# A change to a kernel

A Trainium2 kernel in raw Bass. Each change is traced through the code before it is run; then its result is given, and at the end why.

## The inputs

From the reference program:

~~~python
kernel_name = 'mk_gps_d1_gnn_r8_8e0326'
~~~

The reference program's inputs, by name, type and shape:

~~~text
x: float32 [384, 1024]
src: int32 [6528]
dst: int32 [6528]
edge_type_5: int32 [6528]
L0_gnn_edge_type_weights: float32 [4]
L0_gnn_wq: float32 [1024, 1024]
L0_gnn_bq: float32 [1024]
L0_gnn_wk: float32 [1024, 1024]
L0_gnn_bk: float32 [1024]
L0_gnn_wv: float32 [1024, 1024]
L0_gnn_bv: float32 [1024]
L0_gnn_wiq: float32 [1024, 1024]
L0_gnn_biq: float32 [1024]
L0_gnn_wik: float32 [1024, 1024]
L0_gnn_bik: float32 [1024]
L0_gnn_wiv: float32 [1024, 1024]
L0_gnn_biv: float32 [1024]
L0_gnn_wo: float32 [1024, 1024]
L0_gnn_bo: float32 [1024]
L0_mix_Wqkv: float32 [1024, 3072]
L0_mix_W1: float32 [64, 64]
L0_mix_b1: float32 [64]
L0_mix_W2: float32 [64, 1]
L0_mix_b2: float32 [1]
L0_mix_Wout: float32 [1024, 1024]
L0_mix_bout: float32 [1024]
L0_ffn_q_node_w: float32 [15, 1024]
L0_ffn_q_node_b: float32 [15]
L0_ffn_q_w1: float32 [16, 1024, 64]
L0_ffn_q_b1: float32 [16, 64]
L0_ffn_q_w2: float32 [16, 64, 1024]
L0_ffn_q_b2: float32 [16, 1024]
L0_ffn_k_node_w: float32 [15, 1024]
L0_ffn_k_node_b: float32 [15]
L0_ffn_k_w1: float32 [16, 1024, 64]
L0_ffn_k_b1: float32 [16, 64]
L0_ffn_k_w2: float32 [16, 64, 1024]
L0_ffn_k_b2: float32 [16, 1024]
L0_ffn_v_node_w: float32 [15, 1024]
L0_ffn_v_node_b: float32 [15]
L0_ffn_v_w1: float32 [16, 1024, 64]
L0_ffn_v_b1: float32 [16, 64]
L0_ffn_v_w2: float32 [16, 64, 1024]
L0_ffn_v_b2: float32 [16, 1024]
~~~

## The kernel

This version passes the check below. Parts that the changes do not touch are left out, as marked.

~~~python
from contextlib import ExitStack
import concourse.bass as bass
from concourse import mybir
F32 = mybir.dt.float32
F32R = mybir.dt.float32r
BF16 = mybir.dt.bfloat16
I32 = mybir.dt.int32
ALU = mybir.AluOpType
ACT = mybir.ActivationFunctionType
AX_X = mybir.AxisListType.X
P = 128
N = 384
D = 1024
NT = N // P
KT = D // P
MB = 256
GROUPS = D // MB
DH = 64
# ... lines 19 to 21 left out
LEAVES = 16
# ... lines 23 to 29 left out
U_GNN = 6 * GROUPS
U_OUT = U_GNN + 3 * GROUPS
U_FFN = U_OUT + 2 * GROUPS
UNITS = U_FFN + 6 * GROUPS
U_SORT = U_FFN + GROUPS
# ... lines 35 to 46 stand in the diff
    return n % 2 if n < U_DEEP else (n - U_DEEP) % 4
def raw_turn(n):
# ... lines 49 to 68 left out
class Steps:
    def __init__(self, eng, sem):
        self.eng, self.sem, self.n, self.it, self.per = eng, sem, 0, None, 0
# ... lines 72 to 76 left out
    def done(self, ins):
        self.n += 1
        ins.then_inc(self.sem, 1)
        self.eng.wait_ge(self.sem, self.n if self.it is None else self.it * self.per + self.n)
# ... lines 81 to 84 left out
PAIRS = NT + GROUPS - 1
ROWS = PAIRS * P
K_FILLS = 2 * NT
FILL_AT, FILLINGS = U_K0 + 8, 2 * NT + 6 + 1
TILES = 2 * PAIRS + NT
BACK = PAIRS + 2
def tile_of_pair(i):
# ... lines 92 to 97 stand in the diff
T_GNN0 = 14 * GROUPS
def t_gnn(g, h, t):
# ... lines 100 to 125 left out
def program(nc, x, wstream, ecols, pp_in, table, w1m, w2m, bo, bout, nodes, leaf_b, xs, xsel, hs, ys, out):
    with ExitStack() as ctx:
        def sb(name, shape, dt):
            return ctx.enter_context(nc.sbuf_tensor(name, shape, dt))
        def region(name, kib, *layouts):
            made = []
            for layout in layouts:
                with ExitStack() as s:
                    made.append([s.enter_context(nc.sbuf_tensor(n, sh, dt)) for n, sh, dt in layout])
            sb(name, [P, int(kib * 256)], F32)
            return made
        def sem(name):
            return ctx.enter_context(nc.semaphore(name))
        ident = sb("ident", [P, P], F32)
        pp = sb("pp", [P, PP], F32)
        raw = sb("raw", [P, 2, KT * MB], F32)
        act3 = [P, KT, N]
        T_X, T_Q, T_K, T_V = 0, KT, 2 * KT, 3 * KT
        slots01, pad, tile8 = 2 * KT * MB, 1024, KT * N
        to_x, to_q, to_k, to_v = (slots01 + pad + i * tile8 for i in range(4))
# ... lines 146 to 152 stand in the diff
                [("hi_to_pad", [P, slots01], F32), ("w1_raw", [P, 3 * DH], F32), ("w1_hi", [P, 3 * DH], F32R),
                 ("w1_lo", [P, 3 * DH], F32R), ("row_e", [HG, N], F32)],
                [("hi_to_pad2", [P, slots01], F32), ("mask01", [P, 2, N], F32)],
                [("hi_to_v", [P, to_v], F32), ("mask0", [P, NT, N], F32), ("diag", [P, 2, P], F32)],
                [("hi_to_x2", [P, to_x], F32), ("oTm_hi", act3, F32R), ("oTg_hi", act3, F32R), ("y_acc", [P, NT, D], F32),
                 ("node_raw", [P, KT, 48], F32), ("node_hi", [P, KT, 48], F32R), ("node_lo", [P, KT, 48], F32R),
                 ("neg_leaf", [P, D], BF16), ("nsel", [P, N], BF16), ("h_tmp", [P, N], F32),
                 ("dec", [P, NT, 3, LEAVES], F32), ("lev1", [P, NT * 3, 2], F32), ("lev2", [P, NT * 3, 4], F32),
                 ("lev3", [P, NT * 3, 8], F32), ("sel", [P, NT * 3, LEAVES], F32),
# ... lines 162 to 176 stand in the diff
                [("lo_to_pad", [P, slots01], F32), ("hid", [P, 2, N], F32), ("w2bd", [P, 2, HG], F32),
                 ("eidx", [P, ET], I32), ("ew", [P, ET], F32)],
                [("lo_to_pad2", [P, slots01], F32), ("mask2", [P, N], F32), ("rinv", [P, NT, 2, DH], F32)],
                [("lo_to_v_half", [P, to_v + tile8 // 2], F32), ("ecol_i", [P, 3, ET], I32), ("ecol", [P, 3, ET], F32),
# ... lines 181 to 190 stand in the diff
        w4_hi_half, w4_lo_half = (a[:, :, :].rearrange("p a b -> p (a b)").rearrange("p (q m) -> p q m", m=512)
                                  for a in (w4_hi, w4_lo))
        w_hi, w_lo = ([a[:, s * KT:(s + 1) * KT, :] for s in range(4)] for a in (w4_hi, w4_lo))
        mask8 = [mask01[:, 0, :], mask01[:, 1, :], mask2[:, :]]
        (q_st, q_lo, k_st, v_st), (x1, b2_st, b1_st, b_raw) = region(
                "region_heads", 24,
                [("q_st", [P, 2, 2, N], F32R), ("q_lo", [P, 2, 2, N], F32R), ("k_st", [P, 2, 2, N], F32R),
                 ("v_st", [P, NT, HG, 2, DH], F32R)],
                [("x1", [P, NT, D], F32), ("b2_st", [P, D], F32R), ("b1_st", [P, D], F32R), ("b_raw", [LEAVES, D], F32)])
        b1_by_group = b1_st[:, :].rearrange("p (g m) -> p g m", m=MB)
        top, low16 = slice(0, LEAVES), slice(32, 32 + LEAVES)
        top_q, low_q = slice(DH, DH + LEAVES), slice(DH + 32, DH + 32 + LEAVES)
        lower_half, upper_half = slice(0, DH), slice(DH, P)
        v_hi, v_lo = v_st[:, :, :, 0, :], v_st[:, :, :, 1, :]
        (nat,), (o_acc,), (y_ring,), (out_sb,) = region(
            "region_nat", 12, [("nat", [P, NT, D], F32)], [("o_acc", act3, F32)],
            [("y_ring", [P, NT, D], F32)],
            [("out_sb", [P, NT, D], F32)])
        (x_sb,), (p_ring, pT_hi, pT_lo), (xT_hi, xT_lo, h_nat), (y_ring2,) = region(
            "region_x", 18, [("x_sb", [P, NT, D], F32)],
            [("p_ring", [P, PR, N], F32), ("pT_hi", [P, NT, N], F32R), ("pT_lo", [P, NT, N], F32R)],
            [("xT_hi", [P, 2, KT, P], F32R), ("xT_lo", [P, 2, KT, P], F32R), ("h_nat", [P, 2, MB], F32)],
            [("y_ring2", [P, NT, D], F32)])
# ... lines 214 to 227 left out
        s_bank = [bank(f"s_bank{i}") for i in range(3)]
        t_bank = [bank(f"t_bank{i}") for i in range(2)]
        o_bank = bank("o_bank")
# ... lines 231 to 263 left out
        bias_zeroed, nsel_ready = sem("bias_zeroed"), sem("nsel_ready")
        b_hi_ready, b_ready, b1_masked = sem("b_hi_ready"), sem("b_ready"), sem("b1_masked")
        route_set, counts_ready, counted, rows_ready = sem("route_set"), sem("counts_ready"), sem("counted"), sem("rows_ready")
        rows_filled, rows_out = sem("rows_filled"), sem("rows_out")
        xg_in, sel_in = [sem(f"xg_in{s}") for s in range(4)], [sem(f"sel_in{s}") for s in range(2)]
# ... lines 269 to 280 stand in the diff
        block = ctx.enter_context(nc.Block())
# ... lines 282 to 286 left out
        def _(sp):
# ... lines 288 to 291 left out
            for n in range(2, UNITS):
                if FILL_AT <= n < FILL_AT + 2 * NT:
                    f, part = divmod(n - FILL_AT, NT)
                    sp.dma_start(xs[f][part * MB:(part + 1) * MB, :], x[0:MB, :]).then_inc(rows_filled, 16)
                elif FILL_AT + 2 * NT <= n < FILL_AT + 2 * NT + 6:
                    f, half = divmod(n - FILL_AT - 2 * NT, 2)
                    sp.dma_start(xsel[f][half * N:(half + 1) * N, :], x[:, 0:LEAVES]).then_inc(rows_filled, 16)
# ... lines 299 to 316 left out
        def _(pool):
            own = Steps(pool, pool_step)
            def split_lo(n):
                pool.wait_ge(w_hi_ready, n + 1)
                to = w_slot(n)
                nc.gpsimd.tensor_tensor(flat(w_lo[to][:, :, :]), raws[raw_slot(n)], flat(w_hi[to][:, :, :]),
                                        ALU.subtract).then_inc(w_lo_pool, 1)
# ... lines 324 to 434 left out
            def bias_rows(k):
                pool.wait_ge(b_ready, k)
                pool.dma_start(b_raw[:, :], leaf_b[k]).then_inc(b_in, 16)
            def mask_b1(k):
                pool.wait_ge(b_in, 16 * (k + 1))
                own.done(nc.gpsimd.affine_select(out=b_raw[:, :], in_=b_raw[:, :], compare_op=ALU.is_ge, fill=-BIG,
                                                 base=0, pattern=[[1, D]], channel_multiplier=-DH))
                nc.gpsimd.affine_select(out=b_raw[:, :], in_=b_raw[:, :], compare_op=ALU.is_ge, fill=-BIG,
                                        base=DH - 1, pattern=[[-1, D]], channel_multiplier=DH).then_inc(b1_masked, 1)
            def rows_of(f, t):
                return bass.IndirectOffsetOnAxis(ap=row_of[:, NT * t + f:NT * t + f + 1], axis=0)
# ... lines 446 to 448 left out
            def load_pair(i):
# ... lines 450 to 452 left out
                pool.dma_start(xg[r % 4], xs[f][p * P:(p + 1) * P, :]).then_inc(xg_in[r % 4], 16)
            def load_sel(f):
                b = (1, 0, 0)[f]
                if f == 2:
                    pool.wait_ge(st_full, 2)
                pool.dma_start(sel_g[:, b, :, :], xsel[f].rearrange("(s p) l -> p s l", p=P)).then_inc(sel_in[b], 16)
            def store_pair(i):
# ... lines 460 to 462 left out
                pool.dma_start(ys[f][p * P:(p + 1) * P, :], y_at[i]).then_inc(y_out[i % NT], 16)
# ... lines 464 to 480 stand in the diff
            pool.wait_ge(ln_a, 2 * NT)
            pool.wait_ge(rows_filled, 16 * FILLINGS)
            def sort_rows(f):
                for t in range(NT):
                    nc.gpsimd.indirect_dma_start(xs[f - 1], rows_of(f, t), nat[:, t, :], None,
                                                 bounds_check=ROWS - 1, oob_is_err=False).then_inc(rows_out, 16)
            def sort_sel(f):
                for t in range(NT):
                    nc.gpsimd.indirect_dma_start(xsel[f], rows_of(f, t), sel[:, NT * t + f, :], None,
                                                 bounds_check=ROWS - 1, oob_is_err=False).then_inc(sel_out, 16)
            sort_rows(1)
            sort_sel(1)
            pool.wait_ge(rows_out, 16 * NT)
            load_pair(0)
            pool.wait_ge(sel_out, 16 * NT)
            load_sel(1)
            for i in range(1, 4):
                load_pair(i)
# ... lines 499 to 536 stand in the diff
            bring_back(1)
# ... lines 538 to 541 left out
        def _(act):
            own = Steps(act, act_step)
            act.dma_start(pp[:, :], pp_in).then_inc(small_in, 16)
            act.dma_start(ecol_i[:, :, :], ecols).then_inc(small_in, 16)
            def split_hi(n):
                s, to = raw_slot(n.base), w_slot(n.base)
                act.wait_ge(raw_in[s], 16 * raw_turn(n.base))
                if n.it is None and U_OUT + 6 <= n.base <= U_FFN:
                    act.wait_ge(wo_full, WO_END[n.base - U_OUT - 6])
# ... lines 551 to 817 left out
            nc.scalar.activation(h_tmp[0:48, :], s_bank[0][0:48, 0:N], ACT.Copy).then_inc(o_free, 1)
            def leaf_bias(k, to, hi_rows):
                act.wait_ge(b_in, 16 * (k + 1))
                if to is b1_st:
                    act.wait_ge(b1_masked, k // 3 + 1)
                nc.scalar.activation(to[hi_rows, :], b_raw[:, :], ACT.Copy).then_inc(b_hi_ready, 1)
            def take_tile(r):
                i = pair_of_tile(r)
                if i is not None and i >= 2:
                    act.wait_ge(h_full, i - 1)
# ... lines 828 to 863 stand in the diff
                if i >= NT:
# ... lines 865 to 887 stand in the diff
            take_hn(1)
            for f in range(2):
                i0, n0 = PAIRS * f, U_FIRST[f]
                for p in range(PAIRS):
                    if 0 < p < PAIRS - 1:
                        take_tile(tile_of_pair(i0 + p + 1))
                    if p + f == 1:
# ... lines 895 to 913 stand in the diff
                    for p in range(PAIRS):
# ... lines 915 to 917 left out
                            split_hi(Index(u0 + GROUPS + p - NT))
# ... lines 919 to 936 stand in the diff
                nc.scalar.activation(pf_ring[:, t, :], s_bank[q % 3][:, 0:N], ACT.Exp, bias=nbias[:, t:t + 1],
                                     scale=FFN_SCALE, accum_out=esum[:, t:t + 1]).then_inc(e_done, 1)
            def take_v(t):
                act.wait_ge(back_in[t], 32)
                nc.scalar.activation(vf_hi[:, t, :], y_ring[:, t, :], ACT.Copy).then_inc(vf_hi_ready, 1)
            def take_last(t):
                act.wait_ge(t_full, T_FFN0 + t + 1)
                nc.scalar.activation(pTf_hi[:, :, t * P:(t + 1) * P],
                                     t_bank[t % 2][:, 0:N].rearrange("p (m n) -> p m n", n=P),
                                     ACT.Copy).then_inc(t_hi, 1)
# ... lines 947 to 956 left out
        def _(dve):
# ... lines 958 to 961 left out
            def split_lo(n):
                to = w_slot(n.base)
                dve.wait_ge(w_hi_ready, n.value(1, 1))
                V.tensor_tensor(flat(w_lo[to][:, :, :]), raws[raw_slot(n.base)], flat(w_hi[to][:, :, :]), ALU.subtract) \
                 .then_inc(w_lo_ready, 1)
# ... lines 967 to 1337 left out
            def leaf_bias(k, to, hi_rows, lo_rows):
                dve.wait_ge(b_hi_ready, k + 1)
                V.tensor_tensor(to[lo_rows, :], b_raw[:, :], to[hi_rows, :], ALU.subtract).then_inc(b_ready, 1)
# ... lines 1341 to 1370 left out
            V.tensor_scalar(nsel[0:LEAVES, :], o_bank[0:LEAVES, 0:N], -1.0, 1.0, ALU.mult, ALU.add) \
             .then_inc(nsel_ready, 1)
            def take_tile(r):
                i = pair_of_tile(r)
# ... lines 1375 to 1388 stand in the diff
                V.tensor_tensor(hT_lo[:, p, :, :], o_bank[:, 0:MB].rearrange("p (c n) -> p c n", n=P), hT_hi[:, p, :, :],
                                ALU.subtract).then_inc(hT_ready, 1)
            def take_y(i):
                if i >= NT:
# ... lines 1393 to 1404 stand in the diff
            first_linear(1)
            leaf_bias(0, b1_st, top, low16)
# ... lines 1407 to 1415 left out
            for f in range(2):
                i0, n0 = PAIRS * f, U_FIRST[f]
                for p in range(PAIRS):
                    if 0 < p < PAIRS - 1:
# ... lines 1420 to 1436 stand in the diff
                        if p == 0:
# ... lines 1438 to 1458 stand in the diff
                own.done(V.reduce_max(nbias[:, t:t + 1], s_bank[q % 3][:, 0:N], AX_X))
                V.tensor_scalar(nbias[:, t:t + 1], nbias[:, t:t + 1], -FFN_SCALE, None, ALU.mult) \
                 .then_inc(e_in, 1)
            def take_v(t):
                dve.wait_ge(vf_hi_ready, t + 1)
                V.tensor_tensor(vf_lo[:, t, :], y_ring[:, t, :], vf_hi[:, t, :], ALU.subtract).then_inc(vf_ready, 1)
            def take_last(t):
                dve.wait_ge(t_hi, hi_turn(T_FFN0 + t) + 1)
                at = slice(t * P, (t + 1) * P)
                V.tensor_tensor(pTf_lo[:, :, at], t_bank[t % 2][:, 0:N].rearrange("p (m n) -> p m n", n=P),
                                pTf_hi[:, :, at], ALU.subtract).then_inc(t_free, 1)
# ... lines 1470 to 1486 left out
        def _(pe):
# ... lines 1488 to 1920 left out
            def pair_T(r, halves=(0, 1)):
                if 0 in halves:
                    pe.wait_ge(xg_in[r % 4], 16 * (r // 4 + 1))
                for j in halves:
                    if r:
                        pe.wait_ge(xT_ready, 2 * (r - 1) + j + 1)
                    for c in range(4):
                        k = 4 * j + c
# ... lines 1929 to 1942 stand in the diff
                n = Index(U_FFN + u)
                def leaf_mask(m, out, u=u):
                    if u == 0 and m == 0:
                        pe.wait_ge(nsel_ready, 1)
                    cols = slice(u * MB + m * P, u * MB + (m + 1) * P)
                    return mm(out, neg_leaf[:, cols], nsel[:, :], start=False, stop=True)
                def in_first(m, k):
                    if (u, m, k) == (1, 0, 1):
                        for i in range(2):
                            leaf_mask(i, t_bank[i][:, 0:N], u=0).then_inc(g_full, 1)
                    if (u, m, k) == (1, 0, 3):
                        count()
                    if (u, m, k) == (3, 0, 6):
# ... lines 1956 to 1966 stand in the diff
                group_of[0:1, 0:3 * PAIRS], engines=(mybir.EngineType.PE,), min_val=0, max_val=GROUPS - 1,
                skip_runtime_bounds_check_because="a count of three comparisons")
            def w_at(a, f, p, per, k):
                if p == 0:
# ... lines 1971 to 1983 stand in the diff
                    if c == 0:
                        taken(Index(OUT_FILL0))
                    for t in ((0, 1), (2,))[c]:
# ... lines 1987 to 2025 stand in the diff
                    unit_ready(Index(U_FIRST[f] + p))
                if i < 2:
                    taken(Index(OUT_FILL0 - 1 + i))
                else:
                    pe.wait_ge(h_ready, i - 1)
                out = g_bank[i % 2][:, 0:MB]
                for k in range(KT):
                    if k % 4 == 0:
                        pe.wait_ge(xT_ready, 2 * tile_of_pair(i) + k // 4 + 1)
                    hi, lo = (w_at(a, f + 1, p, KT, k) for a in (w4_hi, w4_lo))
                    mm(out, xT_hi[:, i % 2, k, :], hi, start=k == 0, stop=False)
                    mm(out, xT_lo[:, i % 2, k, :], hi, start=False, stop=False)
                    mm(out, xT_hi[:, i % 2, k, :], lo, start=False, stop=False)
                    between(k)
# ... lines 2040 to 2070 stand in the diff
                       start=False, stop=True).then_inc(y_full, 1)
                    between(half)
            for f in range(2):
                i0 = PAIRS * f
                for p in range(PAIRS):
                    def in_pair(k):
                        if k == 6 and p < PAIRS - 2:
# ... lines 2078 to 2101 stand in the diff
            def last_scores(t, between=None):
# ... lines 2103 to 2109 stand in the diff
                        last = mm(s_bank[q % 3][:, 0:N], a[:, k, c], b[:, k, :], start=k == 0 and a is qf_hi and b is kf_hi,
                                  stop=k == KT - 1 and a is qf_lo)
                    if between:
                        between(k)
                last.then_inc(s_full, 1)
            def last_T(t):
# ... lines 2116 to 2122 stand in the diff
                last.then_inc(t_full, 1)
            def in_scores(k):
# ... lines 2125 to 2130 left out
            for i in range(2 * NT):
                t, half = divmod(i, 2)
                c, cols = slice(t * P, (t + 1) * P), slice(half * 512, (half + 1) * 512)
                if i == 0:
                    pe.wait_ge(h_ready, 2 * PAIRS)
# ... lines 2136 to 2145 left out
def kernel(**inputs):
# ... lines 2147 to 2149 left out
    def arr(name):
        return np.asarray(inputs[name])
# ... lines 2152 to 2165 left out
    first = {f: units(arr(f"L0_ffn_{f}_w1").transpose(1, 0, 2).reshape(D, D)) for f in "qkv"}
    second = {f: leaf_rows(arr(f"L0_ffn_{f}_w2").reshape(D, D)) for f in "qkv"}
# ... lines 2168 to 2172 left out
    for u, w in enumerate(list(t["wq"]) + list(t["wk"]) + list(t["wv"])):
        mix[chain_unit(u)] = w
# ... lines 2175 to 2181 stand in the diff
    def wide(v):
# ... lines 2183 to 2195 left out
    ecols = np.stack([arr(n).reshape(ET, P).T for n in ("src", "dst", "edge_type_5")], axis=1)
    def blocks(b):
# ... lines 2198 to 2204 stand in the diff
        "wstream": wstream,
# ... lines 2206 to 2227 left out
~~~

## The check

Each version is built for the chip and then run in the instruction-level simulator with its race detector on. The run must end, and the outputs must be finite and agree with the reference within bounds. A version can fail by a data race, a semaphore race, a deadlock, NaN or inf, wrong values, a read of memory that it has not written, or a refusal by the build. The simulator fills memory that was never written with NaN and refuses most reads of bytes that still belong to an earlier tile. The race detector takes semaphore waits and drains, with what follows from them, as order. Queue order serves between TensorE's matmuls and transposes, except in the row-tile case below; on another engine it does not order a compute instruction's write after an earlier compute instruction's read, whatever the distance. It also counts as data races, when nothing orders them, two engines on one PSUM bank and 32-partition quadrant, reads included; two matmuls from different row tiles of one tiling mode into one bank and quadrant; and two Pool instructions in which different Q7 cores both read or both write the same 16 partitions, the cores being counted from each operand's start partition. A wait on an engine's compute instruction covers its earlier compute instructions. Most reads of SBUF or PSUM bytes last written under another tensor's name are refused, padding included.

## Change 1, to the kernel above

~~~diff
--- before.py
+++ after.py
@@ -35,12 +35,13 @@
 U_DEEP = U_FFN + 2
 U_STAGE = [U_SORT + GROUPS * s for s in range(5)]
 U_FIRST, U_SECOND = [U_STAGE[0], U_STAGE[3]], [U_STAGE[1], U_STAGE[2], U_STAGE[4]]
+BRANCH = (1, 0, 2)
 U_K0, U_A0, U_Q0 = 0, 1, 2
 def mix_v(g):
     return 3 + 6 * g
 def chain_unit(u):
     return U_A0 if u == 0 else mix_v((u - 1) // 3) + (1, 2, 4)[(u - 1) % 3] if u < 10 else mix_v(3) + u - 9
-ON_POOL = (U_A0, mix_v(0), mix_v(0) + 1, U_GNN + 4, U_GNN + 5, U_GNN + 7, U_GNN + 8, U_GNN + 10, U_GNN + 11, U_OUT + 1, U_SECOND[0], U_SECOND[0] + 1)
+ON_POOL = (U_A0, mix_v(0), mix_v(0) + 1, U_GNN + 4, U_GNN + 5, U_GNN + 7, U_GNN + 8, U_GNN + 10, U_GNN + 11, U_OUT + 1)
 def w_slot(n):
     return n % 4 if n >= U_SORT else n % 2
 def raw_slot(n):
@@ -92,6 +93,8 @@
     return i if i < BACK else i + NT
 def pair_of_tile(r):
     return None if BACK <= r < BACK + NT else r if r < BACK else r - NT
+O_ORDER = [("s", 0), ("s", 1)] + [("h", i) for i in range(PAIRS)] + [("s", 2), ("s", 3)] \
+    + [("h", PAIRS + i) for i in range(PAIRS)] + [("s", 4), ("s", 5)] + [("h", 2 * PAIRS + i) for i in range(PAIRS)]
 T_MIX0 = 0
 def t_mix(g, k):
     return Index(T_MIX0 + 14 * g.base + k, g.it, 14 * g.step)
@@ -146,7 +149,7 @@
         (w4_hi,), (_, act_hi), (_, w1_raw, w1_hi, w1_lo, row_e), (_, mask01), (_, mask0, diag), \
             (_, oTm_hi, oTg_hi, y_acc, node_raw, node_hi, node_lo, neg_leaf, nsel, h_tmp, dec, lev1, lev2, lev3, sel,
              counts, before, rowf, starts, groupf, ones_b, tri_b), \
-            (_, hq_hi, hq_win), (_, raw2, xg2), (vf_hi, _, pTf_hi, _, qf_hi, kf_hi, hT_hi, hT_lo), (_, pf_ring) = region(
+            (_, hq_win), (_, raw2, xg2), (vf_hi, _, pTf_hi, _, kf_hi, qf_hi, hT_hi, hT_lo), (_, pf_ring) = region(
                 "region_hi", 68,
                 [("w4_hi", [P, 4 * KT, MB], F32R)],
                 [("hi_to_x", [P, to_x], F32), ("act_hi", [P, 4 * KT, N], F32R)],
@@ -162,15 +165,15 @@
                  ("counts", [P, NT * 3, 2, GROUPS], BF16), ("before", [P, NT * 3, GROUPS], F32),
                  ("rowf", [P, NT * 3], F32), ("starts", [P, 3, GROUPS], F32), ("groupf", [P, 3 * PAIRS, GROUPS], F32),
                  ("ones_b", [P, P], BF16), ("tri_b", [P, P], BF16)],
-                [("hi_to_q", [P, to_q], F32), ("hq_hi", [P, PAIRS, 2, P], F32R), ("hq_win", [P, PAIRS, MB], F32)],
+                [("hi_to_q", [P, to_q], F32), ("hq_win", [P, PAIRS, MB], F32)],
                 [("hi_to_k2", [P, to_k], F32), ("raw2", [P, KT * MB], F32), ("xg2", [P, D], F32)],
                 [("vf_hi", [P, NT, D], F32R), ("rest_of_slots01", [P, slots01 + pad - NT * D], F32), ("pTf_hi", [P, NT, N], F32R),
-                 ("rest_of_x_hi", [P, (KT - NT) * N], F32), ("qf_hi", act3, F32R), ("kf_hi", act3, F32R),
+                 ("rest_of_x_hi", [P, (KT - NT) * N], F32), ("kf_hi", act3, F32R), ("qf_hi", act3, F32R),
                  ("hT_hi", [P, PAIRS, 2, P], F32R), ("hT_lo", [P, PAIRS, 2, P], F32R)],
                 [("hi_past_pTf", [P, to_x + NT * N], F32), ("pf_ring", [P, NT, N], F32)])
         (w4_lo,), (_, act_lo), (_, hid, w2bd, eidx, ew), (_, mask2, rinv), \
-            (_, ecol_i, ecol, ekey, edup, etmp, tri, junk), (_, oTm_lo, oTg_lo, bo_b, bout_b), (_, hq_lo, hc), (_, raw3, xg3), \
-            (vf_lo, _, pTf_lo, _, qf_lo, kf_lo, xg01, selT, sel_g) = region(
+            (_, ecol_i, ecol, ekey, edup, etmp, tri, junk), (_, oTm_lo, oTg_lo, bo_b, bout_b), (_, hc), (_, raw3, xg3), \
+            (vf_lo, _, pTf_lo, _, kf_lo, qf_lo, xg01, selT, sel_g) = region(
                 "region_lo", 68,
                 [("w4_lo", [P, 4 * KT, MB], F32R)],
                 [("lo_to_x", [P, to_x], F32), ("act_lo", [P, 4 * KT, N], F32R)],
@@ -181,10 +184,10 @@
                  ("ekey", [P, ET], F32), ("edup", [P, ET], F32), ("etmp", [P, ET], F32), ("tri", [P, P], F32), ("junk", [P, 4, P], BF16)],
                 [("lo_to_x2", [P, to_x], F32), ("oTm_lo", act3, F32R), ("oTg_lo", act3, F32R), ("bo_b", [P, D], F32),
                  ("bout_b", [P, D], F32)],
-                [("lo_to_q", [P, to_q], F32), ("hq_lo", [P, PAIRS, 2, P], F32R), ("hc", [P, 2, N], F32)],
+                [("lo_to_q", [P, to_q], F32), ("hc", [P, 2, N], F32)],
                 [("lo_to_k2", [P, to_k], F32), ("raw3", [P, KT * MB], F32), ("xg3", [P, D], F32)],
                 [("vf_lo", [P, NT, D], F32R), ("rest_of_slots01_lo", [P, slots01 + pad - NT * D], F32), ("pTf_lo", [P, NT, N], F32R),
-                 ("rest_of_x_lo", [P, (KT - NT) * N], F32), ("qf_lo", act3, F32R), ("kf_lo", act3, F32R),
+                 ("rest_of_x_lo", [P, (KT - NT) * N], F32), ("kf_lo", act3, F32R), ("qf_lo", act3, F32R),
                  ("xg01", [P, 2, D], F32), ("selT", [P, ROWS], F32R), ("sel_g", [P, 2, PAIRS, LEAVES], F32)])
         xg = [xg01[:, 0, :], xg01[:, 1, :], xg2[:, :], xg3[:, :]]
         raws = [raw[:, 0, :], raw[:, 1, :], raw2[:, :], raw3[:, :]]
@@ -269,12 +272,12 @@
         xT_full, xT_hi_ready, xT_ready = sem("xT_full"), sem("xT_hi_ready"), sem("xT_ready")
         st_full, st_done = sem("st_full"), sem("st_done")
         hn_out, hw_in, sel_out = sem("hn_out"), sem("hw_in"), sem("sel_out")
-        sq_full, sq_act, sq_dve = sem("sq_full"), sem("sq_act"), sem("sq_dve")
+        hn_full, hn_ready = sem("hn_full"), sem("hn_ready")
         h_full, h_ready = sem("h_full"), sem("h_ready")
         hT_full, hT_hi_ready, hT_ready = sem("hT_full"), sem("hT_hi_ready"), sem("hT_ready")
         y_full, y_act, y_dve = sem("y_full"), sem("y_act"), sem("y_dve")
         y_out, back_in = [sem(f"y_out{i}") for i in range(NT)], [sem(f"back_in{t}") for t in range(NT)]
-        kT_full, kT_hi_ready, kT_ready = sem("kT_full"), sem("kT_hi_ready"), sem("kT_ready")
+        qT_full, qT_hi_ready, qT_ready = sem("qT_full"), sem("qT_hi_ready"), sem("qT_ready")
         vf_hi_ready, vf_ready = sem("vf_hi_ready"), sem("vf_ready")
         out_ready, out_done = sem("out_ready"), sem("out_done")
         dve_step, act_step, pool_step = sem("dve_step"), sem("act_step"), sem("pool_step")
@@ -464,17 +467,17 @@
             def stored(f):
                 for s in y_out:
                     pool.wait_ge(s, 16 * (PAIRS // NT) * (f + 1))
-            def bring_q(t):
+            def bring_k(t):
                 r = BACK + t
                 free_tile(r)
-                nc.gpsimd.indirect_dma_start(xg[r % 4], None, ys[0], rows_of(0, t),
+                nc.gpsimd.indirect_dma_start(xg[r % 4], None, ys[0], rows_of(BRANCH[0], t),
                                              bounds_check=ROWS - 1, oob_is_err=False).then_inc(xg_in[r % 4], 16)
             def bring_back(f):
                 if f == 2:
-                    pool.wait_ge(kT_full, K_FILLS)
+                    pool.wait_ge(qT_full, K_FILLS)
                 stored(f)
                 for t in range(NT):
-                    nc.gpsimd.indirect_dma_start(y_ring[:, t, :], None, ys[f], rows_of(f, t),
+                    nc.gpsimd.indirect_dma_start(y_ring[:, t, :], None, ys[f], rows_of(BRANCH[f], t),
                                                  bounds_check=ROWS - 1, oob_is_err=False).then_inc(back_in[t], 16)
             mask_b1(0)
             pool.wait_ge(rows_ready, 1)
@@ -499,38 +502,36 @@
             bias_rows(1)
             sort_sel(0)
             sort_sel(2)
-            sort_rows(2)
-            pool.wait_ge(sel_out, 16 * 3 * NT)
-            load_sel(0)
             load_pair(4)
             load_pair(5)
-            pool.wait_ge(rows_out, 16 * 2 * NT)
-            pool.wait_ge(sq_act, 2)
+            pool.wait_ge(hn_ready, 2)
             for t in range(NT):
                 nc.gpsimd.indirect_dma_start(hs, rows_of(0, t), hq_win[:, t, :], None,
                                              bounds_check=ROWS - 1, oob_is_err=False).then_inc(hn_out, 16)
             pool.wait_ge(hn_out, 16 * NT)
             pool.dma_start(hq_win[:, :, :], hs.rearrange("(s p) m -> p s m", p=P)).then_inc(hw_in, 16)
+            pool.wait_ge(sel_out, 16 * 3 * NT)
+            load_sel(0)
             load_sel(2)
-            split_lo(U_SECOND[0])
+            sort_rows(2)
+            bias_rows(2)
+            pool.wait_ge(rows_out, 16 * 2 * NT)
             load_pair(6)
-            split_lo(U_SECOND[0] + 1)
             load_pair(7)
-            bias_rows(2)
             for i in range(PAIRS):
                 store_pair(i)
                 if i == 3:
                     bias_rows(3)
-                    mask_b1(3)
             store_pair(PAIRS)
             stored(0)
             for t in range(NT):
-                bring_q(t)
+                bring_k(t)
             for i in range(PAIRS + 1, 2 * PAIRS):
                 store_pair(i)
                 if i == PAIRS + 1:
                     load_pair(8)
-                if i == PAIRS + 2:
+                    mask_b1(3)
+                if i == PAIRS + 3:
                     bias_rows(4)
                 if i > PAIRS + 2:
                     load_pair(i - PAIRS + 6)
@@ -828,36 +829,30 @@
                 for j in range(2):
                     act.wait_ge(xT_full, 2 * r + j + 1)
                     ks = slice(4 * j, 4 * j + 4)
-                    to = qf_hi[:, ks, (r - BACK) * P:(r - BACK + 1) * P] if i is None else xT_hi[:, i % 2, ks, :]
+                    to = kf_hi[:, ks, (r - BACK) * P:(r - BACK + 1) * P] if i is None else xT_hi[:, i % 2, ks, :]
                     nc.scalar.activation(to, t_bank[j][:, :].rearrange("p (k n) -> p k n", n=P),
                                          ACT.Copy).then_inc(xT_hi_ready, 1)
-            def take_sel(f, part):
-                act.wait_ge(st_full, 2 * f + part + 1)
-                for r in ((top, low16), (top_q, low_q))[f]:
+            def take_sel(e):
+                act.wait_ge(st_full, e + 1)
+                part = e % 2
+                for r in ((top, low16), (top_q, low_q), (top, low16))[e // 2]:
                     last = nc.scalar.activation(selT[r, part * N:(part + 1) * N], o_bank[top, 0:N], ACT.Copy)
                 last.then_inc(st_done, 1)
             def take_hn(c):
-                act.wait_ge(sq_full, c + 1)
+                act.wait_ge(hn_full, c + 1)
                 n = 2 - c
                 nc.scalar.activation(hq_win[:, 2 * c:2 * c + n, :],
                                      s_bank[c][:, 0:n * MB].rearrange("p (t m) -> p t m", m=MB),
-                                     ACT.Copy).then_inc(sq_act, 1)
-            def take_selq(part):
-                act.wait_ge(sq_full, 3 + part)
-                for r in (top_q, low_q):
-                    last = nc.scalar.activation(selT[r, part * N:(part + 1) * N], s_bank[(2 + part) % 3][top, 0:N], ACT.Copy)
-                last.then_inc(sq_act, 1)
-            def take_hq(p):
-                act.wait_ge(sq_full, 5 + p)
-                nc.scalar.activation(hq_hi[:, p, :, :], s_bank[(4 + p) % 3][:, 0:MB].rearrange("p (c n) -> p c n", n=P),
-                                     ACT.Copy).then_inc(sq_act, 1)
+                                     ACT.Copy).then_inc(hn_ready, 1)
             def take_h(i):
                 if i >= 2:
-                    act.wait_ge(hT_full, i - 1)
+                    act.wait_ge(hT_full, i - 1 + PAIRS * (i // PAIRS))
                 act.wait_ge(h_full, i + 1)
                 nc.scalar.activation(h_nat[:, i % 2, :], g_bank[i % 2][:, 0:MB], ACT.Relu).then_inc(h_ready, 1)
             def take_hT(i):
                 act.wait_ge(hT_full, i + 1)
+                if i >= PAIRS:
+                    act.wait_ge(y_full, 2 * (i - PAIRS + 1))
                 nc.scalar.activation(hT_hi[:, i % PAIRS, :, :], o_bank[:, 0:MB].rearrange("p (c n) -> p c n", n=P),
                                      ACT.Copy).then_inc(hT_hi_ready, 1)
             def take_y(i):
@@ -865,23 +860,23 @@
                     act.wait_ge(y_out[i % NT], 16 * (i // NT))
                 act.wait_ge(y_full, 2 * i + 2)
                 nc.scalar.activation(y_at[i][:, 512:1024], s_bank[(2 * i + 1) % 3][:, :], ACT.Copy).then_inc(y_act, 1)
-            def take_kT(c):
+            def take_qT(c):
                 t, j = divmod(c, 2)
                 if c == 0:
                     act.wait_ge(w_lo_ready, lo_turn(U_SECOND[2] + 1) + 1)
-                act.wait_ge(kT_full, c + 1)
-                nc.scalar.activation(kf_hi[:, 4 * j:4 * j + 4, t * P:(t + 1) * P],
+                act.wait_ge(qT_full, c + 1)
+                nc.scalar.activation(qf_hi[:, 4 * j:4 * j + 4, t * P:(t + 1) * P],
                                      t_bank[c % 2][:, :].rearrange("p (k n) -> p k n", n=P),
-                                     ACT.Copy).then_inc(kT_hi_ready, 1)
+                                     ACT.Copy).then_inc(qT_hi_ready, 1)
             split_hi(Index(U_FFN + 2))
             act.wait_ge(bias_zeroed, 3)
             leaf_bias(0, b1_st, top)
             split_hi(Index(U_FFN + 3))
             split_hi(Index(U_SORT))
             take_tile(0)
-            take_sel(0, 0)
+            take_sel(0)
             take_tile(1)
-            take_sel(0, 1)
+            take_sel(1)
             split_hi(Index(U_SORT + 1))
             split_hi(Index(U_SORT + 2))
             take_hn(0)
@@ -895,19 +890,14 @@
                         split_hi(Index(n0 + 3))
                     if p >= NT:
                         split_hi(Index(n0 + GROUPS + p - NT))
-                    if f == 0 and p in (2, 3):
-                        take_selq(p - 2)
-                    if f == 0 and p > NT:
-                        for q in range(NT):
-                            take_hq(NT * (p - 4) + q)
                     if (f, p) == (0, 1):
                         act.wait_ge(sel_out, 16 * 3 * NT)
                     if p:
-                        take_hT(i0 + p - 1)
+                        take_hT(2 * i0 + p - 1)
                     if (f, p) == (0, 2):
-                        leaf_bias(1, b2_st, top_q)
+                        leaf_bias(1, b2_st, top)
                     if (f, p) == (1, 2):
-                        leaf_bias(4, b2_st, top_q)
+                        leaf_bias(4, b2_st, top)
                     take_h(i0 + p)
                 for b in ((0, 1), (2,))[f]:
                     u0 = U_SECOND[b]
@@ -919,18 +909,22 @@
                         if b == 1 and p in (0, 2):
                             take_tile(PAIRS + p // 2)
                         if b == 2:
-                            take_kT(p)
+                            take_qT(p)
                         take_y(PAIRS * b + p)
-                        if p == 0 and b != 1:
-                            take_hT(i0 + PAIRS - 1)
-                        if (b, p) == (0, 1):
-                            leaf_bias(2, b2_st, top)
+                        if p == 0:
+                            take_hT(PAIRS * (b + 1) - 1)
+                        if b == 0 and p in (1, 2):
+                            take_sel(1 + p)
+                        if b == 0 and p:
+                            take_hT(PAIRS + p - 1)
+                        if (b, p) == (0, 2):
+                            leaf_bias(2, b2_st, top_q)
                         if b == 1 and p < 2:
-                            take_sel(1, p)
+                            take_sel(4 + p)
                         if b == 1 and p >= NT:
                             take_tile(BACK + p - NT)
-                        if (b, p) == (1, 1):
-                            leaf_bias(3, b1_st, top_q)
+                        if (b, p) == (1, 3):
+                            leaf_bias(3, b1_st, top)
             def last_exp(t):
                 q = S_FFN0 + t
                 act.wait_ge(e_in, q + 1)
@@ -1375,14 +1369,10 @@
                 for j in range(2):
                     dve.wait_ge(xT_hi_ready, 2 * r + j + 1)
                     at, cols = slice(4 * j, 4 * j + 4), slice((r - BACK) * P, (r - BACK + 1) * P)
-                    hi, lo = (a[:, at, cols] for a in (qf_hi, qf_lo)) if i is None else \
+                    hi, lo = (a[:, at, cols] for a in (kf_hi, kf_lo)) if i is None else \
                              (a[:, i % 2, at, :] for a in (xT_hi, xT_lo))
                     V.tensor_tensor(lo, t_bank[j][:, :].rearrange("p (k n) -> p k n", n=P), hi,
                                     ALU.subtract).then_inc(xT_ready, 1)
-            def take_hq(p):
-                dve.wait_ge(sq_act, 5 + p)
-                V.tensor_tensor(hq_lo[:, p, :, :], s_bank[(4 + p) % 3][:, 0:MB].rearrange("p (c n) -> p c n", n=P),
-                                hq_hi[:, p, :, :], ALU.subtract).then_inc(sq_dve, 1)
             def take_hT(i):
                 dve.wait_ge(hT_hi_ready, i + 1)
                 p = i % PAIRS
@@ -1393,12 +1383,12 @@
                     dve.wait_ge(y_out[i % NT], 16 * (i // NT))
                 dve.wait_ge(y_full, 2 * i + 1)
                 V.tensor_copy(y_at[i][:, 0:512], s_bank[2 * i % 3][:, :]).then_inc(y_dve, 1)
-            def take_kT(c):
+            def take_qT(c):
                 t, j = divmod(c, 2)
-                dve.wait_ge(kT_hi_ready, c + 1)
+                dve.wait_ge(qT_hi_ready, c + 1)
                 at, cols = slice(4 * j, 4 * j + 4), slice(t * P, (t + 1) * P)
-                V.tensor_tensor(kf_lo[:, at, cols], t_bank[c % 2][:, :].rearrange("p (k n) -> p k n", n=P),
-                                kf_hi[:, at, cols], ALU.subtract).then_inc(kT_ready, 1)
+                V.tensor_tensor(qf_lo[:, at, cols], t_bank[c % 2][:, :].rearrange("p (k n) -> p k n", n=P),
+                                qf_hi[:, at, cols], ALU.subtract).then_inc(qT_ready, 1)
             first_linear(0)
             route()
             split_lo(Index(U_FFN + 2))
@@ -1420,17 +1410,14 @@
                         take_tile(tile_of_pair(i0 + p + 1))
                     if p + f == 1:
                         split_lo(Index(n0 + 3))
-                    if p >= NT and not (f == 0 and p < PAIRS - 1):
+                    if p >= NT:
                         split_lo(Index(n0 + GROUPS + p - NT))
-                    if f == 0 and p > NT:
-                        for q in range(NT):
-                            take_hq(NT * (p - 4) + q)
                     if p:
-                        take_hT(i0 + p - 1)
+                        take_hT(2 * i0 + p - 1)
                     if (f, p) == (0, 2):
-                        leaf_bias(1, b2_st, top_q, low_q)
+                        leaf_bias(1, b2_st, top, low16)
                     if (f, p) == (1, 2):
-                        leaf_bias(4, b2_st, top_q, low_q)
+                        leaf_bias(4, b2_st, top, low16)
                 for b in ((0, 1), (2,))[f]:
                     u0 = U_SECOND[b]
                     for p in range(PAIRS):
@@ -1438,21 +1425,21 @@
                             split_lo(Index(u0 + 3))
                         take_y(PAIRS * b + p)
                         if b == 2:
-                            take_kT(p)
+                            take_qT(p)
                         if b == 1 and p in (0, 2):
                             take_tile(PAIRS + p // 2)
                         if b < 2 and p >= NT:
                             split_lo(Index(u0 + GROUPS + p - NT))
-                        if p == 0 and b != 1:
-                            take_hT(i0 + PAIRS - 1)
-                        if (b, p) == (0, 1):
-                            leaf_bias(2, b2_st, top, low16)
+                        if p == 0:
+                            take_hT(PAIRS * (b + 1) - 1)
+                        if b == 0 and p:
+                            take_hT(PAIRS + p - 1)
+                        if (b, p) == (0, 2):
+                            leaf_bias(2, b2_st, top_q, low_q)
                         if b == 1 and p >= NT:
                             take_tile(BACK + p - NT)
-                        if (b, p) == (1, 1):
-                            dve.wait_ge(b_hi_ready, 4)
-                            V.memset(b1_st[lower_half, :].bitcast(F32), 0.0)
-                            leaf_bias(3, b1_st, top_q, low_q)
+                        if (b, p) == (1, 3):
+                            leaf_bias(3, b1_st, top, low16)
             def last_max(t):
                 q = S_FFN0 + t
                 dve.wait_ge(s_full, q + 1)
@@ -1929,14 +1916,21 @@
                         last = nc.tensor.transpose(t_bank[j][:, c * P:(c + 1) * P], xg[r % 4][:, k * P:(k + 1) * P],
                                                    ident[:, :])
                     last.then_inc(xT_full, 1)
-            def sel_T(f, part):
-                if part:
-                    pe.wait_ge(st_done, 2 * f + 1)
+            def o_taken(event):
+                at = O_ORDER.index(event)
+                if at == 0:
+                    pe.wait_ge(nsel_ready, 1)
+                elif O_ORDER[at - 1][0] == "s":
+                    pe.wait_ge(st_done, O_ORDER[at - 1][1] + 1)
                 else:
-                    pe.wait_ge(sel_in[0], 16 * (f + 1))
-                    pe.wait_ge(hT_ready, PAIRS * f) if f else pe.wait_ge(nsel_ready, 1)
+                    pe.wait_ge(hT_ready, O_ORDER[at - 1][1] + 1)
+            def sel_T(e):
+                b, part = (0, 1, 0)[e // 2], e % 2
+                if part == 0:
+                    pe.wait_ge(sel_in[b], 32 if e == 4 else 16)
+                o_taken(("s", e))
                 for c in range(NT):
-                    last = nc.tensor.transpose(o_bank[0:LEAVES, c * P:(c + 1) * P], sel_g[:, 0, NT * part + c, :], ident[:, :])
+                    last = nc.tensor.transpose(o_bank[0:LEAVES, c * P:(c + 1) * P], sel_g[:, b, NT * part + c, :], ident[:, :])
                 last.then_inc(st_full, 1)
             leaf_tiles()
             for u in range(1, GROUPS):
@@ -1956,11 +1950,11 @@
                         taken(fill_of(Index(U_FFN + 1)))
                         pair_T(0)
                     if (u, m, k) == (3, 1, 1):
-                        sel_T(0, 0)
+                        sel_T(0)
                     if (u, m, k) == (3, 1, 4):
                         pair_T(1)
                     if (u, m, k) == (3, 1, 6):
-                        sel_T(0, 1)
+                        sel_T(1)
                 gemm_T(n, act_hi, act_lo, after=leaf_mask, between=in_first, free=fill_of(n).value() if u == 1 else None)
             pe.wait_ge(rows_ready, 1)
             _, group = nc.values_load_multi_w_load_instructions(
@@ -1971,13 +1965,16 @@
                     return a[:, k, :]
                 return a[:, bass.ds(group[PAIRS * f + p] * per + k, 1), :].rearrange("p a n -> p (a n)")
             def hidden_T(i):
-                pe.wait_ge(h_ready, i + 1)
-                if i % PAIRS:
-                    pe.wait_ge(hT_ready, i)
+                f, p = divmod(i, PAIRS)
+                if f == 1:
+                    pe.wait_ge(hw_in, 16)
+                    src = hq_win[:, p, :]
                 else:
-                    pe.wait_ge(st_done, 2 * (i // PAIRS) + 2)
+                    pe.wait_ge(h_ready, PAIRS * (f // 2) + p + 1)
+                    src = h_nat[:, p % 2, :]
+                o_taken(("h", i))
                 for c in range(2):
-                    last = nc.tensor.transpose(o_bank[:, c * P:(c + 1) * P], h_nat[:, i % 2, c * P:(c + 1) * P], ident[:, :])
+                    last = nc.tensor.transpose(o_bank[:, c * P:(c + 1) * P], src[:, c * P:(c + 1) * P], ident[:, :])
                 last.then_inc(hT_full, 1)
             def q_hidden_rows():
                 for c in range(2):
@@ -1987,39 +1984,19 @@
                         for m in range(2):
                             at = (t - 2 * c) * MB + m * P
                             last = nc.tensor.transpose(s_bank[c][:, at:at + P], hc[:, m, t * P:(t + 1) * P], ident[:, :])
-                    last.then_inc(sq_full, 1)
-            def q_sel_T(part):
-                if part:
-                    pe.wait_ge(sq_act, 1)
-                else:
-                    pe.wait_ge(sel_in[1], 16)
-                for c in range(NT):
-                    last = nc.tensor.transpose(s_bank[(2 + part) % 3][0:LEAVES, c * P:(c + 1) * P],
-                                               sel_g[:, 1, NT * part + c, :], ident[:, :])
-                last.then_inc(sq_full, 1)
-            def q_hidden_T(p):
-                if p == 0:
-                    pe.wait_ge(hw_in, 16)
-                if p < NT:
-                    pe.wait_ge(sq_act, p + 2)
-                else:
-                    pe.wait_ge(sq_dve, p - 2)
-                for c in range(2):
-                    last = nc.tensor.transpose(s_bank[(4 + p) % 3][:, c * P:(c + 1) * P],
-                                               hq_win[:, p, c * P:(c + 1) * P], ident[:, :])
-                last.then_inc(sq_full, 1)
+                    last.then_inc(hn_full, 1)
             def back_T(c):
                 t, j = divmod(c, 2)
                 pe.wait_ge(back_in[t], 16)
                 if c < 2:
                     pe.wait_ge(xT_ready, 2 * TILES)
                 else:
-                    pe.wait_ge(kT_ready, c - 1)
+                    pe.wait_ge(qT_ready, c - 1)
                 for q in range(4):
                     k = 4 * j + q
                     last = nc.tensor.transpose(t_bank[c % 2][:, q * P:(q + 1) * P], y_ring[:, t, k * P:(k + 1) * P],
                                                ident[:, :])
-                last.then_inc(kT_full, 1)
+                last.then_inc(qT_full, 1)
             def first_pair(i, between):
                 f, p = divmod(i, PAIRS)
                 if p < GROUPS:
@@ -2040,31 +2017,28 @@
                 if p == 0:
                     pe.wait_ge(b_ready, 1 + 3 * f)
                 if p in (0, NT):
-                    pe.wait_ge(st_done, 2 * f + 1 + p // NT)
-                rows = slice(0, DH if f == 0 else P)
-                mm(out, selT[rows, p * P:(p + 1) * P], w_at(b1_by_group[rows], f + 1, p, 1, 0),
+                    pe.wait_ge(st_done, 4 * f + 1 + p // NT)
+                mm(out, selT[lower_half, p * P:(p + 1) * P], w_at(b1_by_group[lower_half], f + 1, p, 1, 0),
                    start=False, stop=True).then_inc(h_full, 1)
             def second_pair(b, p, between):
                 if p < GROUPS:
                     unit_ready(Index(U_SECOND[b] + p))
-                if b == 0:
-                    pe.wait_ge(sq_dve, PAIRS if p == 0 else p + 1)
-                    if p in (0, NT):
-                        pe.wait_ge(sq_act, 3 + p // NT)
-                else:
-                    pe.wait_ge(hT_ready, PAIRS * (b - 1) + p + 1)
-                a_hi, a_lo = (hT_hi, hT_lo) if b else (hq_hi, hq_lo)
-                rows = (upper_half, lower_half, upper_half)[b]
+                pe.wait_ge(hT_ready, PAIRS * b + p + 1)
+                if b == 0 and p == 0:
+                    pe.wait_ge(hn_ready, 2)
+                if b == 1 and p in (0, NT):
+                    pe.wait_ge(st_done, 3 + p // NT)
+                rows = (lower_half, upper_half, lower_half)[b]
                 for half in range(2):
                     j = 2 * p + half
                     if b or j >= 3:
                         pe.wait_ge((y_dve, y_act)[(j - 3) % 2], PAIRS * b + (j - 3) // 2 + 1)
                     out = s_bank[j % 3][:, :]
                     for c in range(2):
-                        hi, lo = (w_at(a, b, p, 4, 2 * c + half) for a in (w4_hi_half, w4_lo_half))
-                        mm(out, a_hi[:, p, c, :], hi, start=c == 0, stop=False)
-                        mm(out, a_lo[:, p, c, :], hi, start=False, stop=False)
-                        mm(out, a_hi[:, p, c, :], lo, start=False, stop=False)
+                        hi, lo = (w_at(a, BRANCH[b], p, 4, 2 * c + half) for a in (w4_hi_half, w4_lo_half))
+                        mm(out, hT_hi[:, p, c, :], hi, start=c == 0, stop=False)
+                        mm(out, hT_lo[:, p, c, :], hi, start=False, stop=False)
+                        mm(out, hT_hi[:, p, c, :], lo, start=False, stop=False)
                     if j == 0:
                         pe.wait_ge(b_ready, (2, 3, 5)[b])
                     mm(out, selT[rows, p * P:(p + 1) * P], b2_st[rows, half * 512:(half + 1) * 512],
@@ -2078,24 +2052,24 @@
                             pair_T(tile_of_pair(i0 + p + 2))
                         if (f, p, k) == (0, 0, 3):
                             q_hidden_rows()
-                        if f == 0 and p in (2, 3) and k == 4:
-                            q_sel_T(p - 2)
-                        if f == 0 and p > NT and k in (1, 3, 5):
-                            q_hidden_T(NT * (p - 4) + k // 2)
                         if p and k == 7:
-                            hidden_T(i0 + p - 1)
+                            hidden_T(2 * i0 + p - 1)
                     first_pair(i0 + p, in_pair)
                 for b in ((0, 1), (2,))[f]:
                     for p in range(PAIRS):
                         def in_pair(half):
-                            if (p, half) == (0, 1) and b != 1:
-                                hidden_T(i0 + PAIRS - 1)
+                            if (p, half) == (0, b % 2 ^ 1):
+                                hidden_T(PAIRS * (b + 1) - 1)
+                            if b == 0 and half == 0 and p in (1, 2):
+                                sel_T(1 + p)
+                            if b == 0 and half == 1 and p:
+                                hidden_T(PAIRS + p - 1)
                             if b == 1 and half == 0 and p in (0, 2):
                                 pair_T(PAIRS + p // 2)
                             if b == 1 and half == 1 and p >= NT:
                                 pair_T(BACK + p - NT)
                             if b == 1 and half == 1 and p < 2:
-                                sel_T(1, p)
+                                sel_T(4 + p)
                             if b == 2 and half == 0:
                                 back_T(p)
                         second_pair(b, p, in_pair)
@@ -2103,7 +2077,7 @@
                 q = S_FFN0 + t
                 c = slice(t * P, (t + 1) * P)
                 if t == 0:
-                    pe.wait_ge(kT_ready, K_FILLS)
+                    pe.wait_ge(qT_ready, K_FILLS)
                 pe.wait_ge((y_act, y_dve, y_act)[t], 3 * PAIRS - (t == 0))
                 for k in range(KT):
                     for a, b in ((qf_hi, kf_hi), (qf_hi, kf_lo), (qf_lo, kf_hi)):
@@ -2116,7 +2090,7 @@
                 pe.wait_ge(p_ready, 12 * GROUPS + t + 1)
                 pe.wait_ge(t_free, T_FFN0 + t + 1)
                 if t < 2:
-                    pe.wait_ge(kT_ready, K_FILLS)
+                    pe.wait_ge(qT_ready, K_FILLS)
                 for m in range(NT):
                     last = nc.tensor.transpose(t_bank[t % 2][:, m * P:(m + 1) * P],
                                                pf_ring[:, t, m * P:(m + 1) * P], ident[:, :])
@@ -2175,7 +2149,7 @@
     stream = [mix[n] for n in range(U_GNN)]
     stream += grouped(t["wik"], t["wiq"], t["wiv"])
     stream += list(units(arr("L0_mix_Wout"))) + list(halves(gnn["wo"].T))
-    for w in (first["q"], first["k"], second["q"], second["k"], first["v"], second["v"]):
+    for w in (first["q"], first["k"], second["k"], second["q"], first["v"], second["v"]):
         stream += list(w)
     wstream = np.stack(stream)
     assert wstream.shape == (UNITS, P, KT * MB)
@@ -2198,7 +2172,7 @@
         made = np.zeros((LEAVES, LEAVES, DH), np.float32)
         made[np.arange(LEAVES), np.arange(LEAVES)] = b
         return made.reshape(LEAVES, D)
-    leaf_b = [blocks(arr("L0_ffn_k_b1")), arr("L0_ffn_q_b2"), arr("L0_ffn_k_b2"),
+    leaf_b = [blocks(arr("L0_ffn_k_b1")), arr("L0_ffn_k_b2"), arr("L0_ffn_q_b2"),
               blocks(arr("L0_ffn_v_b1")), arr("L0_ffn_v_b2")]
     arrays = {
         "x": arr("x"),
~~~

### Trace

1. The hunks, in order.
   - `BRANCH` is added, and `U_SECOND[0]` and `U_SECOND[0]+1` leave `ON_POOL`.
   - `O_ORDER` is added for the turns of `o_bank`.
   - Regions: `hq_hi` and `hq_lo` are dropped, `hq_win` and `hc` move to the start of the Q slot, and kf and qf swap slots.
   - Semaphores: `sq_*` become `hn_full`/`hn_ready`, and `kT_*` become `qT_*`.
   - Pool: `bring_k` and the `BRANCH` row indices; `sort_rows(2)`, `load_sel`, `bias_rows` and `mask_b1` move; the splits are removed.
   - ACT and DVE: `take_sel(e)`, `take_hT` for 18 pairs, and new bias places. `take_selq` and `take_hq` go.
   - PE: `o_taken`, `sel_T(e)`, a three-way `hidden_T`, new `second_pair` operands, and new call places in `in_pair`.
   - Host: weight and bias order swapped.

2. Constants: NT=3, GROUPS=1024/256=4, PAIRS=6, ROWS=768, BACK=8.

3. Space and layout. In floats, to_x=5120, to_q=8192, to_k=11264 and to_v=14336. kf takes 8192..11264, qf 11264..14336, `hT_hi` ..15872 and `hT_lo` ..17408. The region is 68*256=17408, so it fits exactly as before. `w4_hi` ends at 8192, below `hq_win` (8192..9728).

4. Does `kf_hi` overwrite `hq_win` while it is read? The last read is `hidden_T(11)`, at b=1, p=0, half 0. `take_tile(8)` writes `kf_hi` after `xT_full` from `pair_T(8)`, at b=1, p=3, which is later on PE. That closes it. qf lies over `raw2` and `xg2`. Its first ACT write waits for `w_lo_ready` of `U_SECOND[2] + 1`, and `back_T` waits `xT_ready, 2 * TILES`. The last units, `U_SECOND[2]+2` and +3, use raw slots 0 and 1, so slots 2 and 3 are free by then.

5. Branch consistency. The second-layer stream is now k, q, v. `w_at(a, BRANCH[b], ...)` picks group rows 1, 0, 2, and the gathers use `rows_of(BRANCH[..], t)`. `leaf_b` holds k b1, k b2, q b2, v b1, v b2. `second_pair` reads halves lower, upper, lower, matching `b2_st` writes 1 (top), 2 (top_q) and 4 (top). The values agree.

6. Selection loads. `load_sel(1)` uses buffer 0, `load_sel(0)` buffer 1 and `load_sel(2)` buffer 0 again after `st_full` 2. `sel_T` reads buffers (0,1,0) and waits 16, 16 and 32. These agree.

7. Pool order: `sort_rows(2)` now comes after the `hw_in` DMA, and `rows_out, 16 * 2 * NT` is waited only before `load_pair(6)`. `sort_rows(2)` reads `nat`, over which `y_ring` lies. Does anything order `take_y(0)` after that read? Before, PE waited `hw_in` for b=0, and Pool issued that DMA only after the `rows_out` wait. Now `second_pair(0, 0)` waits `hT_ready` 1, `hn_ready` 2 and `b_ready` 2, none of which follows from the completion of `sort_rows(2)`. The definition of `y_at` is left out, so the target of pair 0 is only inferred. `y_ring2` overlaps `xT_hi`, which `take_tile(6)` writes with no `y_out` wait, so `y_ring` is likely. This stays a possible data race.

8. The turns of `o_bank`. `O_ORDER` by index: 0 ("s",0), 1 ("s",1), 2..7 ("h",0..5), 8 ("s",2), 9 ("s",3), 10..15 ("h",6..11), 16 ("s",4), 17 ("s",5), 18 onward ("h",12..17). `o_taken(event)` waits for the entry at `at - 1`. It must match the order in which PE issues the events.

9. First trips. During the last f=-1 unit PE issues `sel_T(0)` and then `sel_T(1)`. Event s0 waits `nsel_ready` and s1 waits `st_done` 1. In the first pairs, p=1..5 call `hidden_T(0..4)`. h0 waits `st_done` 2, and h1 waits `hT_ready` 1. ACT supplies `take_sel(0)` and `take_sel(1)` before its loop. These run.

10. Middle trips, b=0. At p=0, `(p, half) == (0, b % 2 ^ 1)` parses as (0%2)^1 = 1, so half 1 calls `hidden_T(5)`, which waits `hT_ready` 5. That is satisfied. At p=1, half 0, `sel_T(1 + p)` = `sel_T(2)` waits for h5, `hT_ready` 6. DVE calls `take_hT(5)` at p=0, so that passes. `st_full` becomes 3 and ACT's `take_sel(2)` gives `st_done` 3.

11. At p=1, half 1, PE calls `hidden_T(PAIRS + p - 1)` = `hidden_T(6)`. Here f,p = 1,0, so it waits `hw_in` 16. It then runs `o_taken(("h", 6))`: index 10, previous entry index 9 = ("s", 3), hence `pe.wait_ge(st_done, 4)`. Can `st_done` reach 4 at this point? The fourth increment is ACT's `take_sel(3)`, behind `act.wait_ge(st_full, 4)`. The fourth `st_full` comes from `sel_T(3)`, which PE issues at b=0, p=2, half 0, later in its own queue. PE waits for ACT, and ACT waits for an instruction behind PE's wait.

12. Could some other increment fill the count? `st_done` is incremented only by `take_sel`, once per event. `first_pair` and `second_pair` only wait on it. `st_full` is incremented only by `sel_T`. Neither semaphore gets another printed increment, so the cycle stands on every schedule.

13. Is the between order really half 0 then half 1? `second_pair` runs `for half in range(2)` and ends each trip with `between(half)`. The issue order is s2, h6, s3, h7, against the list's s2, s3, h6, h7. The mismatch is confirmed.

14. The remaining turns. At b=1, p=0, half 0 issues h11, half 1 issues s4, and p=1 half 1 issues s5; then h12 comes in f=1. These match the list. Pool before the stall: `bias_rows(2)` waits `b_ready` 2, produced in first pair p=2, and `load_pair(4)` and `load_pair(5)` precede the `hn_ready` wait. `hw_in` therefore arrives, and Pool does not stop PE earlier.

15. Bank conflicts on `s_bank`. `take_hn` reads banks 0 and 1. `second_pair(0, 0)` waits `hn_ready` 2 before j=0 and writes bank 2 at j=2. Later reuse waits on `y_dve`/`y_act`, so this part closes.

16. Weighing. The `nat`/`y_ring` overlap is a possible race that depends on an unprinted definition. The wait of `hidden_T(6)` for `st_done` 4 is met on every schedule, because its producer sits behind it in PE's own stream. The run should stop with PE at b=0, p=1, ACT behind `st_full` or `hT_full`, and the rest behind them. The forecast is a deadlock.

Verdict before the run: it deadlocks (chance of passing: 2 in 100).

### Result

The version failed with a data race.

~~~text
RaceCondition: Single-core race (core 0)
WRITE(y_ring) without proper synchronization with prior op READ(nat) that updates rows_out to 64, but this WRITE only waited on rows_out >= 48. The prior op is SDMA packets on SWDGE queue 0 (qPoolDynamic) engines 0,1,2,3,4,5,6,7,8,9,10,11,12,13,14,15 (#94 on engine 0).
Prior Instruction I-663 :  PL DMACopy out=[dt.float32@xs1_set:[[1024, 768], [1, 1024]]] in=[dt.float32@nat_set:[[3072, 128], [1, 1024]], dt.int32@row_of_set+2:[[9, 128], [1, 1]], R[Pool_val_767_661]] queue=qPoolDynamic mode=Copy oob_is_err=False cce_op=AluOpType.bypass single_packet=False ant_dge_precooked=False  update:S[rows_out]+=16
Current Instruction I-3526 : DVE TensorCopy wait:S[y_full]>=1 out=[dt.float32@y_ring_set:[[3072, 128], [1, 512]]] in=[dt.float32@s_bank0_set:[[512, 128], [1, 512]]]  update:S[y_dve]++1
~~~

## Trying a fix

Step 7 found it: I-663, the first `sort_rows(2)` DMA, takes `rows_out` to 64, while I-3526's `y_ring` write knows only 48. PE must wait for 96 before any `y_full`, covering DVE and ACT. Step 11's deadlock follows; `O_ORDER` needs PE's issue order.

~~~diff
--- before.py
+++ after.py
@@ -94,6 +94,6 @@
 def pair_of_tile(r):
     return None if BACK <= r < BACK + NT else r if r < BACK else r - NT
-O_ORDER = [("s", 0), ("s", 1)] + [("h", i) for i in range(PAIRS)] + [("s", 2), ("s", 3)] \
-    + [("h", PAIRS + i) for i in range(PAIRS)] + [("s", 4), ("s", 5)] + [("h", 2 * PAIRS + i) for i in range(PAIRS)]
+O_ORDER = [("s", 0), ("s", 1)] + [("h", i) for i in range(PAIRS)] + [("s", 2), ("h", PAIRS), ("s", 3)] \
+    + [("h", PAIRS + i) for i in range(1, PAIRS)] + [("s", 4), ("s", 5)] + [("h", 2 * PAIRS + i) for i in range(PAIRS)]
 T_MIX0 = 0
 def t_mix(g, k):
@@ -2027,4 +2027,5 @@
                 if b == 0 and p == 0:
                     pe.wait_ge(hn_ready, 2)
+                    pe.wait_ge(rows_out, 16 * 2 * NT)
                 if b == 1 and p in (0, NT):
                     pe.wait_ge(st_done, 3 + p // NT)
~~~

All six sorting DMAs bring `rows_out` to 96, and Pool issues them without needing a second-layer pair, so PE's wait closes the race without a cycle. With the new list, h6 waits `st_done` 3, s3 waits `hT_ready` 7 and h7 waits `st_done` 4, each produced by an earlier PE event and in the order of ACT and DVE. The left-out lines of `load_pair`, `free_tile` and `y_at` remain the risk, along with later overlaps that the first fault hid. A pass is likely. Chance of passing: 80 in 100.

The patched version passed the check.

The patched version passed; it was not run on a chip. It cures the race, since PE's wait precedes the first `y_full`. "PE must wait for 96" is too strong: waits at the first `take_y` of both DVE and ACT would also do, and would not hold back the matmuls of `second_pair(0, 0)`, an overlap given up here. The `O_ORDER` hunk was not tested alone, so the run proves neither the deadlock nor that this hunk is needed.

## Why change 1 failed

The Trainium skill's DMA page gives the deciding rule: only the full completion count shows that a DMA has finished. Before the change, Pool waited for all the `sort_rows` DMAs before the `hw_in` DMA; `q_hidden_T(0)` waited `hw_in`, and `second_pair(0, 0)` needed its result through `sq_dve`. Without that order a chip could overwrite rows still being read and send wrong data to `xs[1]` (not run).

The trace in hindsight. Step 7 found the very race but left it "possible". It held back because `y_at` is not printed, although its own argument from `take_tile(6)` already ruled against `y_ring2` and pointed to `y_ring`, which lies over `nat`.

Step 16 then ranked the two wrongly. Its sentence that the wait of `hidden_T(6)` for `st_done` 4 "is met on every schedule" holds only for a run that gets that far, and it did not compare when the two faults arise. The first `y_full` comes from b=0, p=0, half 0, and PE stalls only at p=1, half 1. DVE's `take_y(0)` needs nothing behind the stall, and the detector judges missing order, not timing, so the race comes first.

The deadlock of steps 10 to 13 follows from the printed code, but no run shows it. The patched version does not have it: its `O_ORDER` places `("h", PAIRS)` between `("s", 2)` and `("s", 3)`, matching PE's issue order.

Step 9's "last f=-1 unit" is a wrong label; the calls sit in `in_first` at u=3. Step 15 places j=2 in `second_pair(0, 0)`, but with `j = 2 * p + half` it belongs to `second_pair(0, 1)`; the conclusion there does not depend on it.

To carry over. When a DMA that reads a buffer is moved past the transfer whose semaphore indirectly guarded that buffer's reuse, trace the first overwrite on each engine back to the DMA's full completion count. When two faults are found, compare the loop trips at which each is reached before ranking them.
